# A change to a kernel

A Trainium2 kernel in raw Bass. Each change is traced through the code before it is run; then its result is given, and at the end why.

## The inputs

From the reference program:

~~~python
kernel_name = 'mk_flamingo_gated_d1_seqx_r2_9f6bb4'
~~~

The reference program's inputs, by name, type and shape:

~~~text
x: float32 [2, 2048, 512]
ctx_1024: float32 [2, 154, 512]
g_xattn: float32 [1]
g_ffn: float32 [1]
L0_xattn_wq: float32 [512, 1024]
L0_xattn_wk: float32 [512, 1024]
L0_xattn_wv: float32 [512, 1024]
L0_xattn_wo: float32 [1024, 512]
L0_xattn_bo: float32 [512]
L0_xattn_w1: float32 [512, 2048]
L0_xattn_b1: float32 [2048]
L0_xattn_w2: float32 [2048, 512]
L0_xattn_b2: float32 [512]
L0_xattn_ln1_g: float32 [512]
L0_xattn_ln1_b: float32 [512]
L0_xattn_ln2_g: float32 [512]
L0_xattn_ln2_b: float32 [512]
L0_ffn_Wg: float32 [8, 512]
L0_ffn_W1: float32 [8, 512, 2048]
L0_ffn_b1: float32 [8, 2048]
L0_ffn_W2: float32 [8, 2048, 512]
L0_ffn_b2: float32 [8, 512]
~~~

## The kernel

This version passes the check below. Parts that the changes do not touch are left out, as marked.

~~~python
from contextlib import ExitStack
import concourse.bass as bass
from concourse import mybir
F32 = mybir.dt.float32
F16 = mybir.dt.float16
I32 = mybir.dt.int32
U32 = mybir.dt.uint32
ALU = mybir.AluOpType
ACT = mybir.ActivationFunctionType
AX = mybir.AxisListType.X
P = 128
RSQRT_MAGIC = 1597463007.0
EPS = 1e-5
L2_FLOOR = 1e-24
WS = 256.0
XS = 64.0
HS = 32.0
QK_BACK = 1.0 / (WS * XS)
# ... lines 19 to 24 left out
        self.eng, self.sem, self.n = eng, sem, 0
# ... lines 26 to 28 left out
    def wait(self):
        if self.n:
            self.eng.wait_ge(self.sem, self.n)
# ... lines 32 to 36 left out
DENSE = 8
SLOTS = 32
# ... lines 39 to 48 stand in the diff
    return [(e[0], 0, int(e[1])) for e in order.split()]
# ... lines 50 to 66 left out
def turn_tiles(i):
    return [2 * (i % 2), 2 * (i % 2) + 1] if i < 4 else [0, 1, 2, 3]
# ... lines 69 to 71 left out
    at = {(DENSE - 1, s): [n] for n, s in enumerate((1, 3, 5, 8, 12, 14, 17, 19, 21, 25, 29))}
    at[DENSE, 3] = [11]
# ... lines 74 to 95 left out
def phase_events(g):
# ... lines 97 to 108 stand in the diff
        for j in range(4):
            put(6 * j + 3, ("Z", g - 1, j))
            put(6 * j + 6, ("H", g - 1, j))
# ... lines 112 to 125 stand in the diff
    if g == 4:
        put(26, ("s1", 0), ("ex", 0), ("s2", 0))
# ... lines 128 to 137 stand in the diff
        put(0, ("Y", 7, 0), ("Y", 7, 1))
# ... lines 139 to 143 left out
        put(9, ("H", 7, 1), ("L", 7, 0))
        put(10, ("H", 7, 2), ("L", 7, 1))
        put(11, ("H", 7, 3), ("L", 7, 2))
# ... lines 147 to 167 stand in the diff
            for n in range(4):
                put(10 + 10 * b + 2 * n, ("O", 2, b, n))
            put(20 + 11 * b, ("M", 2, b))
    if g >= DENSE + 3:
# ... lines 172 to 178 stand in the diff
            e = ITEMS[i + 2][0]
# ... lines 180 to 187 left out
def build(nc, t):
    x_d, ctx_d = t["x"], t["ctx_1024"]
    B, S, D = x_d.shape
    CTX = ctx_d.shape[1]
    INNER = t["L0_xattn_wq"].shape[1]
    MLP = t["L0_xattn_w1"].shape[1]
    E = t["L0_ffn_Wg"].shape[0]
    K = D // P
    CT = INNER // P
    FT = MLP // P
    HD = 64
    NT = B * S // P
    TB = S // P
    CHUNKS = NT // 4
    HALF = CHUNKS // 2
    TOPK = 256
    REST = CTX - P
    assert (D, INNER, MLP, E, B, CHUNKS, 4 * FT * 2) == (512, 1024, 2048, 8, 2, DENSE, 128)
# ... lines 206 to 211 stand in the diff
    def walk():
        for g in range(PHASES):
            for p in range(SLOTS):
                yield from PLAN[g][p]
# ... lines 216 to 221 stand in the diff
    for c in range(CHUNKS):
        for j in range(4):
            assert U["C", c, j] == U["B", c, j] + 1
    def batches(g):
        return (0, 1) if g < DENSE else ITEMS[g - DENSE][1]
    def tokens(g):
        return 4 * P if len(batches(g)) == 2 else 2 * P
    def x_half(g):
        if g < DENSE:
            return g % 2, 0
        i = g - DENSE
        return (i // 2, 2 * P * (i % 2)) if i < 4 else (i % 2, 0)
# ... lines 234 to 256 left out
    with ExitStack() as ctx:
        def sb(name, shape, dt=F32):
            return ctx.enter_context(nc.sbuf_tensor("sb_" + name, shape, dt))
        def sem(name):
            return ctx.enter_context(nc.semaphore(name))
        WQP = sb("wq_wp0", [P, 4 * 4096], F16)
        WP1 = sb("wp1", [P, 2 * 4096], F16)
# ... lines 264 to 268 left out
        wp = [[cols(WQP, 8192 + i * 4096, 4096, CT) for i in range(2)],
              [cols(WP1, i * 4096, 4096, CT) for i in range(2)]]
# ... lines 271 to 277 left out
        ARENA = sb("arena", [P, 4 * 2048])
        acc = [ARENA[:, i * 4096:i * 4096 + 2048].rearrange("p (j n) -> p j n", j=4) for i in range(2)]
        xnT = [[ARENA[:, i * 4096 + 2048 + h * 1024:i * 4096 + 3072 + h * 1024].bitcast(F16)
                .rearrange("p (k n) -> p k n", k=K) for h in range(2)] for i in range(2)]
# ... lines 282 to 284 left out
        QX = sb("qb_xh", [P, 3 * D])
        qb = QX[:, 0:2 * D].rearrange("p (h n) -> p h n", h=2)
        xh = QX[:, 2 * D:3 * D]
        xs = W2[:, 3 * 4096:4 * 4096].bitcast(F32).rearrange("p (j n) -> p j n", j=4)
        xn = sb("xn", [P, D])
        xT = sb("xT", [P, 2, K, P], F16)
        sq = sb("sq", [P, D])
        QREG = sb("qreg", [P, 2048])
        qn = QREG[:, 0:1024].rearrange("p (h n) -> p h n", h=2)
        qT = QREG[:, 1024:2048].bitcast(F16).rearrange("p (h c n) -> p h c n", h=2, c=CT)
        mT = W2[:, 0:4096].bitcast(F32).rearrange("p (b c n) -> p b c n", b=2, c=CT)
        HREG = sb("hreg", [P, 2048])
        gf = HREG[:, 0:1024].rearrange("p (i n) -> p i n", i=2)
        hT = HREG[:, 1024:2048].bitcast(F16).rearrange("p (i h n) -> p i h n", i=2, h=2)
# ... lines 299 to 309 left out
        ident = sb("ident", [P, P])
# ... lines 311 to 313 left out
        rows = sb("rows", [P, 6, D])
# ... lines 315 to 317 left out
        PV = sb("wg_vals", [P, D])
# ... lines 319 to 330 left out
        tile_id = sb("tile_id", [P, NT // B])
# ... lines 332 to 357 stand in the diff
        mw = [WQP[:, i * 4096:(i + 1) * 4096] for i in range(MW_RING)]
        def prob_of(b):
            return prob[:, b * TB:(b + 1) * TB, :]
# ... lines 361 to 363 left out
        py = ctx.enter_context(nc.psum_tensor("py", [P, 4, 512], F32))
        ph = ctx.enter_context(nc.psum_tensor("ph", [P, 2, 512], F32))
        pa = ctx.enter_context(nc.psum_tensor("pa", [P, 2, 512], F32))
        def bank_for(e):
            if e in PRO_FRONT:
                return ph[:, "GF".index(e[0]), :]
            return pa[:, U[e] % 2, :]
# ... lines 371 to 383 left out
        kv_done = sem("context_free")
        kv_sq = sem("k_squares_used")
        s_mz = sem("mT_zeroed")
        s_pool0 = sem("pool_consts")
# ... lines 388 to 397 left out
        xh_ready = sem("xh_ready")
        qb_ready = sem("qb_ready")
        xn_norm = sem("xn_normed")
        xn_ready = sem("xn_ready")
        acc_ready = sem("acc_ready")
        pe_aux = sem("pe_aux")
# ... lines 404 to 409 stand in the diff
        h_split = sem("h_split")
        s2_done = sem("s2_done")
# ... lines 412 to 415 left out
        dve = sem("dve_chain")
# ... lines 417 to 422 stand in the diff
        tk_oh = sem("topk_onehot")
# ... lines 424 to 428 left out
        s_g = [sem(f"gathered{q}") for q in range(4)]
        s_sc = [sem(f"scattered{q}") for q in range(4)]
        GATHERED, seen = {}, [0] * 4
# ... lines 432 to 477 left out
        KV = {e: n for n, e in enumerate(kv_list())}
# ... lines 479 to 487 left out
        def _(sp):
# ... lines 489 to 496 left out
            def load_dense(i):
                if i < DENSE_RING:
                    sp.wait_ge(kv_done, KV["t", i] + 1)
                else:
                    sp.wait_ge(dn_lo, i - DENSE_RING + 1)
# ... lines 502 to 509 stand in the diff
                w2s = W2_d[e, m * 2 * P:(m + 1) * 2 * P, :].rearrange("(f p) n -> p f n", p=P)
                sp.dma_start(raw_up(n), w1s).then_inc(s_mw[0][n % 2], 16)
                sp.dma_start(raw_down(n), w2s).then_inc(s_mw[1][n % 2], 16)
            for b in range(B):
                sp.dma_start(ctx_t[b], ctx_d[b, 0:P, :]).then_inc(s_ctx, 16)
# ... lines 515 to 552 left out
            def store_z(c, j):
                sp.wait_ge(z_ready, 4 * c + j + 1)
                at = row0(c % HALF, j)
                sp.dma_start(z_rows[c // HALF][at:at + P, :], z_slot(c, j)).then_inc(s_zst[j % 2], 16)
            def load_b2(i):
                if i >= 2:
                    sp.wait_ge(y_evac, EVAC[DENSE + i - 2, y_banks(DENSE + i - 2)[-1]])
                else:
# ... lines 561 to 566 stand in the diff
                if g >= DENSE:
                    load_b2(g - DENSE)
                for p in range(SLOTS):
# ... lines 570 to 572 left out
                                load_dense(i)
# ... lines 574 to 583 stand in the diff
            for q in range(4):
                sp.wait_ge(s_sc[q], 16 * SCATTERED[len(ITEMS)][q])
        @block.gpsimd
        def _(pool):
# ... lines 588 to 591 left out
            ch(pool.iota(tile_id[:, :], pattern=[[P, TB]], base=0, channel_multiplier=1,
                         allow_small_or_imprecise_dtypes=True))
            ch(pool.memset(below16[:, :], 1.0))
            pool.iota(iota16[:, :], pattern=[[1, TOPK]], base=0, channel_multiplier=0,
                      allow_small_or_imprecise_dtypes=True).then_inc(s_pool0, 1)
            ch.wait()
            pool.affine_select(out=ident[:, :], in_=ident[:, :], compare_op=ALU.not_equal, fill=1.0,
# ... lines 599 to 604 stand in the diff
                pool.memset(vctx[i], 0.0).then_inc(s_pool0, 1)
# ... lines 606 to 627 left out
            def gather(i):
                e, of = ITEMS[i]
                pool.wait_ge(tk_ids, max(LIST_AT[e, b] for b in of) + 1)
                for s in range(2):
                    pool.wait_ge(s_zst[s], 32 * (HALF if of == (0,) else CHUNKS))
                for n, q in enumerate(turn_tiles(i)):
                    if i < 2:
# ... lines 635 to 641 stand in the diff
                        in_offset=bass.IndirectOffsetOnAxis(ap=ids[:, e, at:at + 1], axis=0),
                        bounds_check=S - 1, oob_is_err=False).then_inc(s_g[q], 16)
            def scatter(i):
# ... lines 645 to 652 left out
                for n, (q, y) in enumerate(zip(turn_tiles(i), out_tiles(i))):
# ... lines 654 to 657 left out
                    pool.indirect_dma_start(
                        out=out_rows[:, :], out_offset=bass.IndirectOffsetOnAxis(ap=rows_out[:, e, at:at + 1], axis=0),
                        in_=y, in_offset=None, bounds_check=B * S - 1, oob_is_err=True,
                        compute_op=ALU.add).then_inc(s_sc[q], 16)
            def event(name, *i):
                if name == "N":
                    norm_affine(*i)
                elif name == "Q":
# ... lines 666 to 672 stand in the diff
            add_bo(0, 0)
            pool.wait_ge(pe_kv, KV["V", 2, 1] + 1)
# ... lines 675 to 687 left out
        def _(act):
# ... lines 689 to 711 left out
            def aux_hi(e, dst, scale=1.0):
                src = bank_for(e)
                act.wait_ge(pe_aux, U[e] + 1)
                if len(dst.shape) == 3:
                    src = src.rearrange("p (k n) -> p k n", k=dst.shape[1])
                act.activation(dst, src, ACT.Copy, scale=scale).then_inc(act_aux, 1)
# ... lines 718 to 722 left out
            def event(e):
# ... lines 724 to 726 left out
                elif name in ("B", "C"):
                    square(e, 8 * i[0] + 2 * i[1] + (name == "C"))
                elif name in ("D", "E"):
                    h = int(name == "E")
# ... lines 731 to 740 stand in the diff
                elif name == "v":
                    group_hi(i[0])
            def gelu(g, s):
                n, N = g * FT + s, tokens(g)
                act.wait_ge(h_ready, n + 1)
                if n >= 2:
                    act.wait_ge(h_split, n - 1)
                if g < DENSE:
                    act.activation(gf[:, s % 2, :], ph[:, s % 2, :], ACT.Gelu, bias=b1d[:, s:s + 1],
                                   scale=QK_BACK).then_inc(gelu_done, 1)
                else:
# ... lines 752 to 760 stand in the diff
                    act.wait_ge(h_ready, (CHUNKS - 1) * FT + 2 * m + 2)
# ... lines 762 to 768 stand in the diff
                    act.wait_ge(s2_done, (CHUNKS - 1) * FT + 2 * m + 2)
                act.wait_ge(s_mw[1][n % 2], 16 * (n // 2 + 1))
                act.activation(conv_down(n)[0], raw_down(n), ACT.Copy, scale=WS).then_inc(mw_hi, 1)
# ... lines 772 to 798 left out
        def _(v):
# ... lines 800 to 823 left out
            def aux_lo(e, hi, lo, scale=None):
                src = bank_for(e)
                v.wait_ge(act_aux, A[e] + 1)
                if scale is None:
                    TT(lo, bank(src, lo), hi, ALU.subtract).then_inc(aux_done, 1)
                else:
                    STT(lo, bank(src, lo), scale, hi, ALU.mult, ALU.subtract).then_inc(aux_done, 1)
# ... lines 831 to 874 left out
            def add_attention(e):
# ... lines 876 to 893 left out
                for k in range(3):
                    ch.wait()
                    ch(TS(w, y, a2, y, ALU.mult, ALU.mult))
                    ch.wait()
# ... lines 898 to 903 stand in the diff
# ... lines 904 to 924 left out
            def softmax(b):
# ... lines 926 to 929 left out
# ... lines 930 to 974 stand in the diff
                b = e[1]
# ... lines 976 to 1008 stand in the diff
            def one_hots(e, b, n4):
                at = LIST_AT[e, b]
                if n4 == 0 and at:
                    v.wait_ge(pe_aux, U[LISTS[at - 1]] + 1)
# ... lines 1013 to 1028 left out
            def event(e):
# ... lines 1030 to 1058 left out
                elif name == "Z":
# ... lines 1060 to 1065 stand in the diff
                    v.wait_ge(pe_aux, U[e] + 1)
                    v.tensor_copy(logit[:, 4 * i[0] + i[1], :], bank_for(e)[:, 0:E]).then_inc(aux_done, 1)
                elif name == "s1":
                    shifted(*i)
                elif name == "s2":
# ... lines 1071 to 1078 stand in the diff
                    positions(e)
                elif name == "O":
# ... lines 1081 to 1102 stand in the diff
                hi, lo = conv_up(n)
                STT(lo, raw_up(n), WS, hi, ALU.mult, ALU.subtract).then_inc(mw_lo, 1)
# ... lines 1105 to 1140 left out
            def constants():
# ... lines 1142 to 1148 left out
                v.tensor_copy(b1m[:, :], py[:, n % 4, 0:E * FT]).then_inc(kv_done, 1)
                v.wait_ge(pe_kv, n + 2)
                v.tensor_copy(b1d[:, :], py[:, (n + 1) % 4, 0:FT]).then_inc(kv_done, 1)
                v.wait_ge(pe_kv, n + 3)
# ... lines 1153 to 1162 stand in the diff
                if name == "t":
# ... lines 1164 to 1174 left out
                elif name == "V":
                    for h in range(2):
                        v.wait_ge(pe_kv, KV[name, i, h] + 1)
                        n = slice(h * 512, (h + 1) * 512)
                        src = bank_of("V", i, h)
# ... lines 1180 to 1186 stand in the diff
                elif name == "m":
                    v.wait_ge(pe_kv, KV[name, i] + 1)
                    v.wait_ge(s_mz, 1)
                    b, h = i // 2, i % 2
                    src = bank_of("m", i).rearrange("p (c n) -> p c n", c=4)
# ... lines 1192 to 1239 left out
        def _(pe):
# ... lines 1241 to 1245 left out
            def transposes(src, out):
                for k in range(K):
                    n = tr(out[:, k * P:(k + 1) * P], src[:, k * P:(k + 1) * P], ident[:, :])
                n.then_inc(pe_aux, 1)
            def split_product(out, lhs, rhs, n):
                for k in range(n):
                    for i, (a, b) in enumerate(PASSES):
                        x = mm(out, lhs(a, k), rhs(b, k), start=(k == 0 and i == 0), stop=(k == n - 1 and i == 2))
                return x
# ... lines 1255 to 1286 left out
            def event(e):
# ... lines 1288 to 1293 left out
                elif i[1]:
                    pe.wait_ge(aux_done, U[name, 0, i[1] - 1] + 1)
                if name == "A":
                    pe.wait_ge(xh_ready, 4 * i[0] + i[1] + 1)
# ... lines 1298 to 1313 stand in the diff
                elif name == "H":
                    pe.wait_ge(z_ready, 4 * i[0] + i[1] + 1)
                    transposes(z_slot(*i), out)
                elif name == "L":
                    pe.wait_ge(aux_done, U["H", *i] + 1)
                    src = zT_slot(*i)
                    for k in range(K):
                        x = mm(out[:, 0:E], src[:, k, :], wgT[:, k, :], start=(k == 0), stop=(k == K - 1))
                    x.then_inc(pe_aux, 1)
                elif name == "pt":
                    pe.wait_ge(tk_prob, i[0] + 1)
# ... lines 1325 to 1342 stand in the diff
                    mm(out[:, 256:256 + E], ones16[:, :], mt[:, 0, n, :], start=(n == 0), stop=(n == TB - 1))
                mm(out[:, 0:256], below16[:, :], mk.rearrange("p g c -> p (g c)"), start=True, stop=False,
                   skip_group_check=True)
                pre4 = out[:, 0:256].rearrange("p (g t e) -> p g t e", g=2, t=TB)
                for n in range(TB - 1):
                    x = mm(pre4[:, :, n + 1:TB, :], ones16[:, :],
                           mt[:, :, n:n + 1, :].broadcast_to([P, 2, TB - 1 - n, E]),
                           start=False, stop=(n == TB - 2), skip_group_check=True)
                x.then_inc(pe_aux, 1)
# ... lines 1352 to 1415 left out
            for g in range(PHASES):
                for p in range(SLOTS):
                    f = p // 2
                    if p % 2 == 0 and f + 1 < FT:
# ... lines 1420 to 1429 stand in the diff
                    for e in PLAN[g][p]:
# ... lines 1431 to 1451 left out
~~~

## The check

Each version is built for the chip and then run in the instruction-level simulator with its race detector on. The run must end, and the outputs must be finite and agree with the reference within bounds. A version can fail by a data race, a semaphore race, a deadlock, NaN or inf, wrong values, a read of memory that it has not written, or a refusal by the build. The simulator fills memory that was never written with NaN and refuses most reads of bytes that still belong to an earlier tile. The race detector takes semaphore waits and drains, with what follows from them, as order. Queue order serves between TensorE's matmuls and transposes, except in the row-tile case below; on another engine it does not order a compute instruction's write after an earlier compute instruction's read, whatever the distance. It also counts as data races, when nothing orders them, two engines on one PSUM bank and 32-partition quadrant, reads included; two matmuls from different row tiles of one tiling mode into one bank and quadrant; and two Pool instructions in which different Q7 cores both read or both write the same 16 partitions, the cores being counted from each operand's start partition. A wait on an engine's compute instruction covers its earlier compute instructions. Most reads of SBUF or PSUM bytes last written under another tensor's name are refused, padding included.

## Change 1, to the kernel above

~~~diff
--- before.py
+++ after.py
@@ -39,10 +39,10 @@
 ITEMS = [(0, (0,)), (1, (0,)), (0, (1,)), (1, (1,))] + [(e, (0, 1)) for e in range(2, 8)]
 PHASES = DENSE + len(ITEMS)
 GROUPS = 8
-STEPS = 15
-TOP_BITS = 2 * STEPS
-AUX = {"A", "B", "C", "D", "E", "F", "G", "H", "L", "pt", "k", "tt", "cp", "M", "T"}
-AUX_ACT = {"A", "B", "C", "D", "E", "G", "T"}
+STEPS = 8
+AUX = {"A", "B", "C", "D", "E", "F", "G", "H", "L", "pt", "k", "tt", "cp", "M"}
+AUX_ACT = {"A", "B", "C", "D", "E", "G"}
+START = (0, 5, 10, 16)
 def first_front():
     order = ("A0 N1 Q1 B0 C0 D0 E0 A1 N2 B1 C1 F0 Q2 D1 E1 A2 N3 B2 C2 G0 F1 Q3 D2 E2 A3 "
              "B3 C3 G1 F2 D3 E3 G2 F3 G3")
@@ -97,12 +97,14 @@
     at = [[] for _ in range(SLOTS)]
     def put(p, *events):
         at[p] += events
-    if 5 <= g < DENSE:
-        for n, p in enumerate((5, 10, 16, 22, 28, 31) if g < DENSE - 1 else (0, 2, 4)):
-            put(p, ("k", 0, 6 * (g - 5) + n))
+    if g in (5, 6):
+        for n, p in enumerate((5, 11, 17, 22)):
+            put(p - 2, ("kc", 0, 4 * (g - 5) + n))
+            put(p, ("k", 0, 4 * (g - 5) + n))
     if g == DENSE - 1:
-        put(8, ("tt", 0))
-        put(10, ("cp", 0))
+        put(3, ("th", 0))
+        put(6, ("tt", 0))
+        put(8, ("cp", 0))
     if 1 <= g < DENSE:
         put(1, *[("Y", g - 1, j) for j in range(4)])
         put(3, ("y", g - 1))
@@ -112,14 +114,14 @@
             put(6 * j + 7, ("L", g - 1, j))
     if g + 1 < DENSE:
         for j in range(4):
-            b = 6 * j
-            for off, name in ((0 if j else 1, "A"), (1 if j else 2, "B"), (2, "C"), (5, "D"), (5, "E"), (7, "F"), (10, "G")):
+            b = START[j]
+            for off, name in ((0, "a"), (2, "B"), (2, "C"), (4, "d"), (8, "F"), (11, "g")):
                 put(b + off, (name, g + 1, j))
             if j < 3:
-                put(b + 3, ("N", g + 1, j + 1), ("Q", g + 1, j + 1))
+                put(START[j + 1] - 3, ("N", g + 1, j + 1), ("Q", g + 1, j + 1))
     if g + 2 < DENSE:
         for j in range(4):
-            put((12, 18, 24, 28)[j], ("R", g + 2, j))
+            put((12, 17, 22, 28)[j], ("R", g + 2, j))
         put(28, ("S", g + 2))
         put(29, ("s", g + 2), ("N", g + 2, 0))
         put(31, ("Q", g + 2, 0))
@@ -128,10 +130,10 @@
         put(28, ("pt", 0))
     if g == DENSE - 1:
         for n in range(4):
-            put(11 + n, ("O", 0, 0, n))
-            put(15 + n, ("O", 1, 0, n))
-        put(16, ("M", 0, 0), ("g", 0))
-        put(20, ("M", 1, 0), ("g", 1))
+            put(9 + n, ("O", 0, 0, n))
+            put(14 + n, ("O", 1, 0, n))
+        put(14, ("M", 0, 0), ("gather", 0))
+        put(19, ("M", 1, 0), ("gather", 1))
         for n, p in enumerate((23, 24, 27, 28)):
             put(p, ("T", n // 2, n))
     if g == DENSE:
@@ -147,21 +149,22 @@
         put(12, ("L", 7, 3), ("s1", 1), ("ex", 1), ("s2", 1))
         put(14, ("pt", 1))
     for k in range(STEPS):
-        s = 17 + 2 * k
-        if g == DENSE + s // SLOTS:
-            put(s % SLOTS, ("k", 1, k))
+        for s, name in ((20 + 3 * k, "kc"), (22 + 3 * k, "k")):
+            if g == DENSE + s // SLOTS:
+                put(s % SLOTS, (name, 1, k))
     if g == DENSE + 1:
-        put(15, ("tt", 1))
-        put(17, ("cp", 1))
+        put(11, ("th", 1))
+        put(13, ("tt", 1))
+        put(15, ("cp", 1))
         put(18, ("O", 0, 1, 0), ("O", 0, 1, 1))
         put(19, ("O", 0, 1, 2), ("O", 0, 1, 3))
-        put(22, ("M", 0, 1), ("g", 2))
+        put(22, ("M", 0, 1), ("gather", 2))
         put(28, ("T", 2, 0))
         put(29, ("T", 2, 1))
     if g == DENSE + 2:
         for n in range(4):
             put(n, ("O", 1, 1, n))
-        put(6, ("M", 1, 1), ("g", 3))
+        put(6, ("M", 1, 1), ("gather", 3))
         put(17, ("T", 3, 2))
         put(19, ("T", 3, 3))
         for b in range(2):
@@ -172,7 +175,7 @@
         i = g - DENSE
         e = ITEMS[i][0]
         if i + 1 < len(ITEMS):
-            put(0, ("g", i + 1))
+            put(0, ("gather", i + 1))
             for q in range(4):
                 put(13 + 3 * q, ("T", i + 1, q))
         if i >= 3 and i + 2 < len(ITEMS):
@@ -206,6 +209,8 @@
     x_rows = x_d.rearrange("b s d -> (b s) d")
     out_rows = t["out"].rearrange("b s d -> (b s) d")
     z_rows = [nc.dram_tensor(f"z_scratch{b}", (S, D), F32, kind="Internal").ap() for b in range(B)]
+    prob_rows = [nc.dram_tensor(f"prob_scratch{b}", (P, P), F32, kind="Internal").ap() for b in range(B)]
+    wp_rows = nc.dram_tensor("wp_scratch", (P, 8192), F16, kind="Internal").ap()
     W1_d, W2_d = t["L0_ffn_W1"], t["L0_ffn_W2"]
     PRO = prologue_schedule()
     PLAN = [phase_events(g) for g in range(PHASES)]
@@ -216,6 +221,7 @@
     AUX_ORDER = [e for e in PRO if e[0] in AUX] + [e for e in walk() if e[0] in AUX]
     U = {e: n for n, e in enumerate(AUX_ORDER)}
     A = {e: n for n, e in enumerate(e for e in AUX_ORDER if e[0] in AUX_ACT)}
+    TURN = {e[1:]: n for n, e in enumerate(e for e in walk() if e[0] == "T")}
     PRO_FRONT = {("F", 0, j) for j in range(4)} | {("G", 0, j) for j in range(4)}
     LISTS = [e for e in walk() if e[0] == "M"]
     LIST_AT = {e[1:]: n for n, e in enumerate(LISTS)}
@@ -332,26 +338,29 @@
         logit = sb("logit", [P, NT, E])
         prob = sb("prob", [P, NT, E])
         smx = sb("smx", [P, 2, TB])
-        thr = sb("thr", [P, 15], I32)
+        steps = sb("steps", [P, STEPS], I32)
+        bits = sb("bits", [P, 4], I32)
         need = sb("need", [P, E])
         ids = sb("ids", [P, E, 4], U32)
         rows_out = sb("rows_out", [P, E, 4], U32)
         gs = sb("gs", [P, E, 4])
         lists = sb("lists", [P, 2, 2])
-        same = sb("same", [P, P])
-        counts = sb("counts", [P, 3])
+        same16 = sb("same16", [P, P], F16)
+        enough = sb("enough", [P, 2], F16)
+        count = sb("count", [P, 1])
+        trash = sb("trash", [P, 2], F16)
         pos = b1raw[:, :, :].rearrange("p i n -> p (i n)")[:, 0:NT * E]
         vals = PV[:, 0:384].bitcast(F16).rearrange("p (c v) -> p c v", v=3)
-        wp0f = WQP[:, 8192:16384].bitcast(F32)
-        scratch = [wp0f[:, 0:3 * D], QX[:, :]]
-        probT = [w[:, 0:P] for w in scratch]
-        thrT = [w[:, P:2 * P] for w in scratch]
-        reach = [w[:, 256:448].bitcast(F16).rearrange("p (q n) -> p q n", q=3) for w in scratch]
-        masks = [w[:, 448:576].bitcast(F16).rearrange("p (g c) -> p g c", g=2) for w in scratch]
-        pre = [w[:, 576:832].rearrange("p (g c) -> p g c", g=2) for w in scratch]
-        sel = [w[:, 832:960] for w in scratch]
-        eqs = [w[:, 960:1088] for w in scratch]
-        ps = [w[:, 1088:1216] for w in scratch]
+        wp1f = WP1[:, :].bitcast(F32)
+        rep = [wp1f[:, 0:2048], rows[:, 2:6, :].rearrange("p i n -> p (i n)")]
+        thrT = QX[:, 0:128]
+        masks = QX[:, 128:256].bitcast(F16).rearrange("p (g c) -> p g c", g=2)
+        pre = QX[:, 256:512].rearrange("p (g c) -> p g c", g=2)
+        sel, eqs, ps = (QX[:, 512 + i * P:640 + i * P] for i in range(3))
+        x_parts = WP1[:, 4096:5120]
+        q_parts = WP1[:, 5120:7168]
+        n_parts = WP1[:, 7168:8192]
+        t_parts = xT[:, :, :, :].rearrange("p h k n -> p (h k n)")
         onehot = QREG[:, :].bitcast(F16).rearrange("p (i n) -> p i n", i=TB)
         zg = xin
         mraw = [WP1[:, i * 4096:(i + 1) * 4096].bitcast(F32) for i in range(2)]
@@ -404,6 +413,12 @@
         act_aux = sem("act_aux")
         aux_done = sem("aux_done")
         sq_used = sem("sq_used")
+        x_hi, x_lo, s_xT = sem("x_high"), sem("x_split"), sem("x_turned")
+        q_hi, q_lo, s_qT = sem("q_high"), sem("q_split"), sem("q_turned")
+        n_hi, n_lo, s_nT = sem("xn_high"), sem("xn_split"), sem("xn_turned")
+        t_hi, t_lo, s_tT = sem("token_high"), sem("token_split"), sem("token_turned")
+        s_wst = sem("wp1_stored")
+        s_wld = sem("wp1_loaded")
         h_ready = sem("h_ready")
         gelu_done = sem("gelu_done")
         h_high = sem("h_high")
@@ -417,6 +432,8 @@
         tk_sub = sem("topk_shifted")
         tk_exp = sem("topk_exp")
         tk_prob = sem("topk_prob")
+        s_pst = [sem(f"topk_stored{b}") for b in range(B)]
+        s_rep = [sem(f"topk_spread{b}") for b in range(B)]
         tk_cnt = sem("topk_counts")
         tk_thr = sem("topk_threshold")
         tk_pos = sem("topk_positions")
@@ -502,8 +519,11 @@
                 sp.dma_start(dense_view(i), dense[i][0]).then_inc(s_dn[i % DENSE_RING], 16)
             def load_group(n):
                 e, m, _ = CONV[n]
-                if n < 2:
-                    sp.wait_ge(aux_done, U["F", CHUNKS - 1, 3] + 1)
+                if n == 0:
+                    sp.wait_ge(tk_cnt, STEPS)
+                elif n == 1:
+                    for s in (s_xT, s_qT, s_nT):
+                        sp.wait_ge(s, 16 * 4 * (CHUNKS - 1))
                 else:
                     sp.wait_ge(mw_lo, 2 * n - 2)
                 w1s = W1_d[e, :, m * 2 * P:(m + 1) * 2 * P].rearrange("(k p) n -> p k n", p=P)
@@ -561,6 +581,40 @@
                     sp.wait_ge(xh_ready, 4 * CHUNKS)
                 e = ITEMS[i][0]
                 sp.dma_start(mb2[i % 2], t["L0_ffn_b2"][e:e + 1, :].broadcast_to([P, D])).then_inc(s_mb2[i % 2], 16)
+            def turn_x(c, j):
+                n, before = 4 * (c - 1) + j, 4 * c + j - 1
+                sp.wait_ge(x_lo, n + 1)
+                sp.wait_ge(pe_aux, U["C", before // 4, before % 4] + 1)
+                sp.dma_start_transpose(out=xT[:, :, :, :].rearrange("p h k n -> p (h k) n"), in_=x_parts).then_inc(s_xT, 16)
+            def turn_q(c, j):
+                n, before = 4 * (c - 1) + j, 4 * c + j - 1
+                sp.wait_ge(q_lo, n + 1)
+                sp.wait_ge(pe_aux, U["F", before // 4, before % 4] + 1)
+                sp.dma_start_transpose(out=qT[:, :, :, :].rearrange("p h c n -> p (h c) n"), in_=q_parts).then_inc(s_qT, 16)
+            def both_parts(buf):
+                return ARENA[:, buf * 4096 + 2048:buf * 4096 + 4096].bitcast(F16).rearrange("p (k n) -> p k n", k=2 * K)
+            def turn_xn(c, j):
+                sp.wait_ge(n_lo, 4 * (c - 1) + j + 1)
+                if c >= 2:
+                    sp.wait_ge(h_ready, FT * (c - 1))
+                sp.dma_start_transpose(out=both_parts(c % 2)[:, :, j * P:(j + 1) * P], in_=n_parts).then_inc(s_nT, 16)
+            def turn_tokens(i, q):
+                buf, at = x_half(DENSE + i)
+                at += P * turn_tiles(i).index(q)
+                sp.wait_ge(t_lo, TURN[i, q] + 1)
+                sp.wait_ge(h_ready, FT * max(g + 1 for g in range(DENSE + i) if x_half(g)[0] == buf and
+                                             (g < DENSE or at - P < x_half(g)[1] + tokens(g) and x_half(g)[1] <= at)))
+                sp.dma_start_transpose(out=both_parts(buf)[:, :, at:at + P], in_=t_parts).then_inc(s_tT, 16)
+            def spread(b):
+                sp.wait_ge(aux_done, U["pt", b] + 1)
+                sp.dma_start(prob_rows[b], rep[b][:, 0:P]).then_inc(s_pst[b], 16)
+                sp.wait_ge(s_pst[b], 16)
+                by_expert = prob_rows[b].rearrange("(t e) n -> e t n", e=E)
+                for c in range(P // E):
+                    sp.dma_start(rep[b][c * E:(c + 1) * E, :].rearrange("p (t n) -> p t n", t=TB),
+                                 by_expert).then_inc(s_rep[b], 16)
+            sp.wait_ge(kv_done, KV["W", B * CT - 1] + 1)
+            sp.dma_start(wp_rows, WP1[:, :]).then_inc(s_wst, 16)
             for g in range(PHASES):
                 if 1 <= g <= DENSE:
                     store_xa(g - 1)
@@ -574,10 +628,24 @@
                     for name, *i in PLAN[g][p]:
                         if name == "Z":
                             store_z(*i)
+                        if name == "a":
+                            turn_x(*i)
+                        if name == "d":
+                            turn_q(*i)
+                        if name == "g":
+                            turn_xn(*i)
+                        if name == "T":
+                            turn_tokens(*i)
+                        if name == "pt":
+                            spread(*i)
                         if name == "F" and i[0] + 1 < CHUNKS:
                             load_x(i[0] + 1, i[1])
                         if name == "v" and i[0] + 2 < len(CONV):
                             load_group(i[0] + 2)
+                if g == HALF - 2:
+                    sp.wait_ge(s_wst, 16)
+                    sp.wait_ge(pe_aux, U["F", HALF - 1, 3] + 1)
+                    sp.dma_start(WQP[:, 8192:16384], wp_rows).then_inc(s_wld, 16)
                 if g == DENSE - 2:
                     load_group(0)
                     load_group(1)
@@ -599,6 +667,8 @@
                                base=0, pattern=[[-1, P]], channel_multiplier=1).then_inc(s_pool0, 1)
             pool.affine_select(out=below16[:, :], in_=below16[:, :], compare_op=ALU.is_gt, fill=0.0,
                                base=0, pattern=[[1, P]], channel_multiplier=-1).then_inc(s_pool0, 1)
+            pool.iota(bits[:, 3:4], pattern=[[0, 1]], base=0, channel_multiplier=1,
+                      allow_small_or_imprecise_dtypes=True).then_inc(s_pool0, 1)
             pool.iota(xh[:, 0:P].bitcast(I32), pattern=[[1, P]], base=P, channel_multiplier=-1,
                       allow_small_or_imprecise_dtypes=True).then_inc(s_pool0, 1)
             for i in (2, 3):
@@ -635,7 +705,7 @@
                         pool.wait_ge(x_used, 4 * CHUNKS)
                     else:
                         before = max(k for k in range(i) if q in turn_tiles(k))
-                        pool.wait_ge(aux_done, U["T", before, q] + 1)
+                        pool.wait_ge(t_lo, TURN[before, q] + 1)
                     at = 2 * of[0] + n
                     pool.indirect_dma_start(
                         out=zg[:, q, :], out_offset=None, in_=z_rows[at // 2][:, :],
@@ -666,7 +736,7 @@
                     add_bo(*i)
                 elif name == "F":
                     x1_affine(*i)
-                elif name == "g":
+                elif name == "gather":
                     gather(*i)
             pool.wait_ge(s_crow, 2)
             norm_affine(0, 0)
@@ -731,10 +801,31 @@
                     aux_hi(e, qT[:, 0, 4 * h:4 * h + 4, :])
                 elif name == "G":
                     aux_hi(e, xnT[i[0] % 2][0][:, :, i[1] * P:(i[1] + 1) * P])
+                elif name == "a":
+                    n = 4 * i[0] + i[1] - 4
+                    act.wait_ge(xh_ready, n + 5)
+                    act.wait_ge(s_xT if n else s_wst, 16 * max(n, 1))
+                    act.activation(x_parts[:, 0:D], xh, ACT.Copy).then_inc(x_hi, 1)
+                elif name == "d":
+                    n = 4 * i[0] + i[1] - 4
+                    act.wait_ge(aux_done, U["C", *i] + 1)
+                    act.wait_ge(s_qT if n else s_wst, 16 * max(n, 1))
+                    act.activation(q_parts[:, 0:INNER], QREG[:, 0:INNER], ACT.Copy).then_inc(q_hi, 1)
+                elif name == "g":
+                    n = 4 * i[0] + i[1] - 4
+                    act.wait_ge(xn_ready, n + 5)
+                    act.wait_ge(s_nT if n else s_wst, 16 * max(n, 1))
+                    act.activation(n_parts[:, 0:D], xn[:, :], ACT.Copy).then_inc(n_hi, 1)
                 elif name == "T":
-                    buf, at = x_half(DENSE + i[0])
-                    at += P * turn_tiles(i[0]).index(i[1])
-                    aux_hi(e, xnT[buf][0][:, :, at:at + P], scale=XS)
+                    n = TURN[tuple(i)]
+                    act.wait_ge(s_g[i[1]], GATHERED[tuple(i)])
+                    if n:
+                        act.wait_ge(s_tT, 16 * n)
+                    else:
+                        act.wait_ge(s_xT, 16 * 4 * (CHUNKS - 1))
+                    if n == 4:
+                        act.wait_ge(pe_aux, U["L", CHUNKS - 1, 3] + 1)
+                    act.activation(t_parts[:, 0:D], zg[:, i[1], :], ACT.Copy, scale=XS).then_inc(t_hi, 1)
                 elif name == "ex":
                     act.wait_ge(tk_sub, i[0] + 1)
                     act.activation(prob_of(i[0]), prob_of(i[0]), ACT.Exp).then_inc(tk_exp, 1)
@@ -752,9 +843,10 @@
                     bias = b1m_of(ITEMS[g - DENSE][0], f_of(g, s))
                     act.activation(gf[:, s % 2, 0:N], ph[:, s % 2, 0:N], ACT.Gelu_apprx_tanh, bias=bias,
                                    scale=QK_BACK).then_inc(gelu_done, 1)
-                    act.wait_ge(gelu_done, n + 1)
+                act.wait_ge(gelu_done, n + 1)
+                if n >= 2:
                     act.wait_ge(s2_done, n - 1)
-                    act.activation(hT[:, s % 2, 0, 0:N], gf[:, s % 2, 0:N], ACT.Copy, scale=HS).then_inc(h_high, 1)
+                act.activation(hT[:, s % 2, 0, 0:N], gf[:, s % 2, 0:N], ACT.Copy, scale=HS).then_inc(h_high, 1)
             def group_hi(n):
                 e, m, r = CONV[n]
                 if r is None:
@@ -762,7 +854,7 @@
                 elif r >= MW_RING:
                     act.wait_ge(s2_done, RING_END[r - MW_RING])
                 elif r >= 2:
-                    act.wait_ge(tk_pos, 1)
+                    act.wait_ge(pe_aux, U["F", CHUNKS - 1, 3] + 1)
                 act.wait_ge(s_mw[0][n % 2], 16 * (n // 2 + 1))
                 act.activation(conv_up(n)[0], raw_up(n), ACT.Copy, scale=WS).then_inc(mw_hi, 1)
                 if r is None:
@@ -898,6 +990,21 @@
                     ch(TS(stat[:, 7, 0:1] if k == 2 else y, w, 1.5, y, ALU.add, ALU.mult))
                 ch.wait()
                 TS(xn[:, :], x1, mv2[:, 0:1], stat[:, 7, 0:1], ALU.subtract, ALU.mult).then_inc(xn_norm, 1)
+            def x_part(c, j):
+                n = 4 * (c - 1) + j
+                v.wait_ge(x_hi, n + 1)
+                TT(x_parts[:, D:2 * D], xh, x_parts[:, 0:D], ALU.subtract).then_inc(x_lo, 1)
+            def q_part(c, j):
+                n = 4 * (c - 1) + j
+                v.wait_ge(q_hi, n + 1)
+                TT(q_parts[:, INNER:2 * INNER], QREG[:, 0:INNER], q_parts[:, 0:INNER], ALU.subtract).then_inc(q_lo, 1)
+            def xn_part(c, j):
+                n = 4 * (c - 1) + j
+                v.wait_ge(n_hi, n + 1)
+                TT(n_parts[:, D:2 * D], xn[:, :], n_parts[:, 0:D], ALU.subtract).then_inc(n_lo, 1)
+            def token_part(i, q):
+                v.wait_ge(t_hi, TURN[i, q] + 1)
+                STT(t_parts[:, D:2 * D], zg[:, q, :], XS, t_parts[:, 0:D], ALU.mult, ALU.subtract).then_inc(t_lo, 1)
             def y_stats(c, j):
                 v.wait_ge(y_evac, EVAC[c, j])
                 ch(v.bn_stats(st[:, j, :], acc[c % 2][:, j, :]))
@@ -930,45 +1037,37 @@
                 ch.wait()
                 TT(prob_of(b), prob_of(b), smx[:, 0, :].unsqueeze(2).broadcast_to([P, TB, E]),
                    ALU.mult).then_inc(tk_prob, 1)
-            T, half = thr[:, 0:1], thr[:, 1:3]
-            cand, add, step, taken = (thr[:, 3 * i:3 * i + 3] for i in range(1, 5))
-            def compare(b):
-                for q in range(3):
-                    n = TS(reach[b][:, q, :], probT[b], cand.bitcast(F32)[:, q:q + 1], None, ALU.is_ge,
-                           ALU.add, accum_out=counts[:, q:q + 1])
-                n.then_inc(tk_cnt, 1)
-                ch(TS(add, add, 2, None, ALU.logical_shift_right))
+            T, cand, taken = (bits[:, i:i + 1] for i in range(3))
+            def shift_of(k):
+                return 4 * (STEPS - 1 - k)
+            def compare(b, k):
+                if k == 0:
+                    v.wait_ge(s_rep[b], 16 * (P // E))
+                ch.wait()
+                ch(TS(trash[:, 0:1].broadcast_to([P, TB * P]), rep[b], (cand if k else steps[:, 0:1]).bitcast(F32), None,
+                      ALU.is_ge, ALU.add, accum_out=count[:, :]))
+                ch.wait()
+                TS(enough[:, 0:1], count[:, :], float(TOPK), None, ALU.is_ge).then_inc(tk_cnt, 1)
             def start_search(e):
                 b = e[1]
-                low = 1 << (TOP_BITS - 2)
+                v.wait_ge(pe_aux, U[e] + 1)
+                if b:
+                    v.wait_ge(xn_ready, 4 * CHUNKS)
+                    v.wait_ge(acc_ready, 4 * CHUNKS)
+                else:
+                    v.wait_ge(s_wst, 16)
                 ch(v.memset(T, 0))
-                for i in range(3):
-                    ch(v.memset(cand[:, i:i + 1], (i + 1) * low))
-                    ch(v.memset(step[:, i:i + 1], (1, 3, 1)[i] * low))
-                    ch(v.memset(add[:, i:i + 1], (i + 1) * low))
-                v.wait_ge(pe_aux, U[e] + 1)
-                v.tensor_copy(probT[b], bank_for(e)[:, 0:P]).then_inc(aux_done, 1)
-                v.wait_ge(aux_done, U[e] + 1)
-                ch.wait()
-                compare(b)
+                v.tensor_copy(rep[b][:, 0:P], bank_for(e)[:, 0:P]).then_inc(aux_done, 1)
             def search_step(e):
                 _, b, k = e
                 v.wait_ge(pe_aux, U[e] + 1)
-                STT(taken, bank_for(e)[:, 0:3], float(TOPK), step, ALU.is_ge, ALU.mult).then_inc(aux_done, 1)
+                TS(taken, bank_for(e)[:, 0:1], -1.0, float(1 << shift_of(k)), ALU.add, ALU.mult).then_inc(aux_done, 1)
                 v.wait_ge(aux_done, U[e] + 1)
                 ch.wait()
-                ch(TT(half[:, 0:1], taken[:, 0:1], taken[:, 1:2], ALU.bitwise_xor))
-                ch(TT(half[:, 1:2], taken[:, 2:3], T, ALU.bitwise_xor))
-                ch(TS(step, step, 2, None, ALU.logical_shift_right))
-                ch.wait()
-                ch(TT(T, half[:, 0:1], half[:, 1:2], ALU.bitwise_xor))
+                ch(TT(T, T, taken, ALU.bitwise_or))
                 ch.wait()
                 if k + 1 < STEPS:
-                    ch(TT(cand, add, T.broadcast_to([P, 3]), ALU.bitwise_or))
-                    ch.wait()
-                    compare(b)
-                else:
-                    v.tensor_copy(thrT[b], T.bitcast(F32).broadcast_to([P, P])).then_inc(tk_thr, 1)
+                    ch(TT(cand, T, steps[:, k + 1:k + 2], ALU.bitwise_or))
             def by_tile(a):
                 return a.rearrange("p (t e) -> p t e", t=TB)
             def mark(e):
@@ -976,33 +1075,33 @@
                 cs = slice(b * TB * E, (b + 1) * TB * E)
                 v.wait_ge(pe_aux, U[e] + 1)
                 T3 = by_tile(bank_for(e)[:, 0:P])
-                TT(by_tile(masks[b][:, 0, :]), prob_of(b), T3, ALU.is_gt)
-                TT(by_tile(masks[b][:, 1, :]), prob_of(b), T3, ALU.is_equal).then_inc(aux_done, 1)
+                TT(by_tile(masks[:, 0, :]), prob_of(b), T3, ALU.is_gt)
+                TT(by_tile(masks[:, 1, :]), prob_of(b), T3, ALU.is_equal).then_inc(aux_done, 1)
                 ch(v.tensor_copy(by_tile(vals[:, cs, 0]), tile_id[:, :].unsqueeze(2).broadcast_to([P, TB, E])))
-                ch(TS(ps[b], prob_of(b).rearrange("p t e -> p (t e)"), 2.0 ** 14, None, ALU.mult))
-                ch.wait()
-                ch(v.tensor_copy(vals[:, cs, 1], ps[b]))
-                ch.wait()
-                ch(TT(vals[:, cs, 2], ps[b], vals[:, cs, 1], ALU.subtract))
+                ch(TS(ps, prob_of(b).rearrange("p t e -> p (t e)"), 2.0 ** 14, None, ALU.mult))
+                ch.wait()
+                ch(v.tensor_copy(vals[:, cs, 1], ps))
+                ch.wait()
+                ch(TT(vals[:, cs, 2], ps, vals[:, cs, 1], ALU.subtract))
             def positions(e):
                 b = e[1]
                 cs = slice(b * TB * E, (b + 1) * TB * E)
                 v.wait_ge(pe_aux, U[e] + 1)
                 src = bank_for(e)
                 ch(TS(need[:, :], src[:, 256:256 + E], -1.0, float(TOPK), ALU.mult, ALU.add))
-                v.tensor_copy(pre[b], src[:, 0:256].rearrange("p (g c) -> p g c", g=2)).then_inc(aux_done, 1)
+                v.tensor_copy(pre, src[:, 0:256].rearrange("p (g c) -> p g c", g=2)).then_inc(aux_done, 1)
                 v.wait_ge(aux_done, U[e] + 1)
                 ch.wait()
                 need3 = need[:, :].unsqueeze(1).broadcast_to([P, TB, E])
-                ch(TT(by_tile(eqs[b]), by_tile(pre[b][:, 1, :]), need3, ALU.is_lt))
-                ch(TT(by_tile(pos[:, cs]), by_tile(pre[b][:, 1, :]), need3, ALU.min))
-                ch.wait()
-                ch(TT(eqs[b], eqs[b], masks[b][:, 1, :], ALU.mult))
-                ch(TT(pos[:, cs], pos[:, cs], pre[b][:, 0, :], ALU.add))
-                ch.wait()
-                ch(TT(sel[b], eqs[b], masks[b][:, 0, :], ALU.add))
-                ch.wait()
-                ch(STT(pos[:, cs], pos[:, cs], 1.0, sel[b], ALU.add, ALU.mult))
+                ch(TT(by_tile(eqs), by_tile(pre[:, 1, :]), need3, ALU.is_lt))
+                ch(TT(by_tile(pos[:, cs]), by_tile(pre[:, 1, :]), need3, ALU.min))
+                ch.wait()
+                ch(TT(eqs, eqs, masks[:, 1, :], ALU.mult))
+                ch(TT(pos[:, cs], pos[:, cs], pre[:, 0, :], ALU.add))
+                ch.wait()
+                ch(TT(sel, eqs, masks[:, 0, :], ALU.add))
+                ch.wait()
+                ch(STT(pos[:, cs], pos[:, cs], 1.0, sel, ALU.add, ALU.mult))
                 ch.wait()
                 TS(pos[:, cs], pos[:, cs], -1.0, None, ALU.add).then_inc(tk_pos, 1)
                 v.wait_ge(tk_pos, b + 1)
@@ -1060,6 +1159,8 @@
                     make_z(*i)
                 elif name == "H":
                     v.wait_ge(pe_aux, U[e] + 1)
+                    if tuple(i) == (CHUNKS - 1, 1):
+                        v.wait_ge(s_tT, 16 * TURN[1, 3] + 16)
                     dst = zT_slot(*i)
                     v.tensor_copy(dst, bank(bank_for(e), dst)).then_inc(aux_done, 1)
                 elif name == "L":
@@ -1071,8 +1172,12 @@
                     softmax(*i)
                 elif name == "pt":
                     start_search(e)
+                elif name == "kc":
+                    compare(*i)
                 elif name == "k":
                     search_step(e)
+                elif name == "th":
+                    v.tensor_copy(thrT, T.bitcast(F32).broadcast_to([P, P])).then_inc(tk_thr, 1)
                 elif name == "tt":
                     mark(e)
                 elif name == "cp":
@@ -1081,22 +1186,19 @@
                     one_hots(*i)
                 elif name == "M":
                     lists_out(e)
+                elif name == "a":
+                    x_part(*i)
+                elif name == "d":
+                    q_part(*i)
+                elif name == "g":
+                    xn_part(*i)
                 elif name == "T":
-                    buf, at = x_half(DENSE + i[0])
-                    at += P * turn_tiles(i[0]).index(i[1])
-                    aux_lo(e, *(xnT[buf][k][:, :, at:at + P] for k in range(2)), scale=XS)
+                    token_part(*i)
                 elif name == "v":
                     group_lo(*i)
             def split_hidden(g, s):
                 n, i, N = g * FT + s, s % 2, tokens(g)
-                if g < DENSE:
-                    v.wait_ge(gelu_done, n + 1)
-                    if n >= 2:
-                        v.wait_ge(s2_done, n - 1)
-                    ch(TS(hT[:, i, 0, :], gf[:, i, :], HS, None, ALU.mult))
-                    ch.wait()
-                else:
-                    v.wait_ge(h_high, n - DENSE * FT + 1)
+                v.wait_ge(h_high, n + 1)
                 STT(hT[:, i, 1, 0:N], gf[:, i, 0:N], HS, hT[:, i, 0, 0:N], ALU.mult, ALU.subtract).then_inc(h_split, 1)
             def group_lo(n):
                 v.wait_ge(mw_hi, 2 * n + 1)
@@ -1153,10 +1255,17 @@
                 v.tensor_copy(wgT[:, :, :],
                               py[:, (n + 2) % 4, 0:K * E].rearrange("p (k e) -> p k e", k=K)).then_inc(kv_done, 1)
                 mod = xh[:, 0:P].bitcast(I32)
-                v.wait_ge(s_pool0, 4)
+                v.wait_ge(s_pool0, 5)
                 ch(TS(mod, mod, E - 1, None, ALU.bitwise_and))
                 ch.wait()
-                ch(TS(same[:, :], mod, 0.0, None, ALU.is_equal))
+                ch(TS(same16[:, :], mod, 0.0, None, ALU.is_equal))
+                ch(TS(bits[:, 0:1], bits[:, 3:4], 3, None, ALU.logical_shift_right))
+                ch.wait()
+                ch(TS(bits[:, 1:2], bits[:, 0:1], 7, None, ALU.min))
+                ch.wait()
+                for k in range(STEPS):
+                    ch(TS(steps[:, k:k + 1], bits[:, int(k == 0):int(k == 0) + 1], shift_of(k), None, ALU.logical_shift_left))
+                ch.wait()
             def kv_piece(name, i):
                 def bank_of(*e):
                     return py[:, KV[e] % 4, :]
@@ -1180,7 +1289,7 @@
                         if i < 2:
                             TS(vctx[i][:, n], src, QK_BACK, None, ALU.mult).then_inc(kv_done, 1)
                         else:
-                            v.wait_ge(s_pool0, 6)
+                            v.wait_ge(s_pool0, 7)
                             TS(vctx[2][0:REST, n], src[0:REST, :], QK_BACK, None, ALU.mult)
                             TS(vctx[3][32:32 + REST, n], src[32:32 + REST, :], QK_BACK, None,
                                ALU.mult).then_inc(kv_done, 1)
@@ -1298,16 +1407,23 @@
                     transposes(xh, out)
                 elif name in ("B", "C"):
                     h = int(name == "C")
-                    pe.wait_ge(aux_done, U["A", *i] + 1)
+                    if i[0]:
+                        pe.wait_ge(s_xT, 16 * (4 * i[0] + i[1] - 3))
+                    else:
+                        pe.wait_ge(aux_done, U["A", *i] + 1)
                     split_product(out, lambda a, k: xT[:, a, k, :],
                                   lambda b, k: wq[b][:, k, h * 512:(h + 1) * 512], K).then_inc(pe_aux, 1)
                 elif name in ("D", "E"):
                     pe.wait_ge(aux_done, U["C", *i] + 1)
                     transposes(qn[:, int(name == "E"), :], out)
                 elif name == "F":
-                    pe.wait_ge(aux_done, U["E", *i] + 1)
-                    split_product(out, lambda a, k: qT[:, a, k, :],
-                                  lambda b, k: wp[i[0] // HALF][b][:, k, :], CT).then_inc(pe_aux, 1)
+                    if i[0]:
+                        pe.wait_ge(s_qT, 16 * (4 * i[0] + i[1] - 3))
+                    else:
+                        pe.wait_ge(aux_done, U["E", *i] + 1)
+                    if i[0] == HALF:
+                        pe.wait_ge(s_wld, 16)
+                    split_product(out, lambda a, k: qT[:, a, k, :], lambda b, k: wp[0][b][:, k, :], CT).then_inc(pe_aux, 1)
                 elif name == "G":
                     pe.wait_ge(xn_ready, 4 * i[0] + i[1] + 1)
                     transposes(xn, out)
@@ -1325,18 +1441,15 @@
                     tr(out[:, 0:P], prob_of(i[0]).rearrange("p t e -> p (t e)"), ident[:, :]).then_inc(pe_aux, 1)
                 elif name == "k":
                     pe.wait_ge(tk_cnt, i[0] * STEPS + i[1] + 1)
-                    mm(out[:, 0:3], same[:, :], counts[:, :], start=True, stop=True).then_inc(pe_aux, 1)
+                    mm(out[:, 0:1], same16[:, :], enough[:, 0:1], start=True, stop=True).then_inc(pe_aux, 1)
                 elif name == "tt":
                     pe.wait_ge(tk_thr, i[0] + 1)
-                    tr(out[:, 0:P], thrT[i[0]], ident[:, :]).then_inc(pe_aux, 1)
+                    tr(out[:, 0:P], thrT, ident[:, :]).then_inc(pe_aux, 1)
                 elif name == "cp":
                     pe.wait_ge(aux_done, U["tt", i[0]] + 1)
-                    ranks(out, masks[i[0]])
+                    ranks(out, masks)
                 elif name == "M":
                     one_list(e, out)
-                elif name == "T":
-                    pe.wait_ge(s_g[i[1]], GATHERED[tuple(i)])
-                    transposes(zg[:, i[1], :], out)
             def ranks(out, mk):
                 mt = mk.rearrange("p g (t e) -> p g t e", t=TB)
                 for n in range(TB):
@@ -1420,10 +1533,10 @@
                         hidden(g, f + 1)
                     elif p % 2 == 0 and g + 1 < PHASES:
                         if g + 1 < DENSE:
-                            pe.wait_ge(aux_done, U["G", g + 1, 3] + 1)
+                            pe.wait_ge(s_nT, 16 * 4 * (g + 1))
                         else:
                             i = g + 1 - DENSE
-                            pe.wait_ge(aux_done, U["T", i, turn_tiles(i)[-1]] + 1)
+                            pe.wait_ge(s_tT, 16 * TURN[i, turn_tiles(i)[-1]] + 16)
                         hidden(g + 1, 0)
                     if p % 2 == 1:
                         down(g, f)
~~~

### Trace

1. Hunks in diff order.
 - `STEPS` becomes 8, T leaves `AUX`, and `START` is added.
 - Slots move: R/N/Q, kc/k, th/tt/cp, a/B/C/d/F/g, and the O/M/gather group.
 - DRAM scratch `prob_rows` and `wp_rows` is added, plus the map `TURN`.
 - New SBUF: `steps`, `bits`, `same16`, `enough`, `count`, `trash`. `rep` overlays WP1 and `rows[2:6]`; top-k scratch moves to QX; the `*_parts` lie in WP1 and xT.
 - New semaphores: x/q/n/t hi, lo and turned, `s_wst`, `s_wld`, `s_pst`, `s_rep`.
 - SP gains DMA transposes, `spread`, and a WP1 store and reload. `load_group` gets new waits.
 - Pool gets an iota for `bits` and a changed gather wait.
 - ACT gets a/d/g/T copies, a dense hT high part, and a new `group_hi` wait.
 - DVE gets the low parts, a nibble search, and an extra wait at H(7,1).
 - PE waits on the turned semaphores.

2. Search values. `bits[:,0]` is partition>>3, so 0..15, and `bits[:,1]` is min(.,7). Step 0 shifts by 28, giving at most 0x70000000, a positive fp32. Step 1 shifts by 24 and step 7 by 0. `same16` sums `enough` over partitions equal mod 8, which are the 16 candidates of one expert. `taken` = (sum-1)*2^shift. A softmax value is at most 0x3f800000, so the top nibble is at most 3. Sixteen values per step in steps 1 to 7 cover the 28 bits below that nibble, so the arithmetic is sound.

3. Are `count` and `enough` overwritten too early? The TS that reads `count` increments `tk_cnt`. PE waits for it and increments `pe_aux`, and `search_step` waits for that before the next kc. Closed. `load_group(0)` waits `tk_cnt` 8, and kc7 of batch 0 sits in phase 6 slot 20, before the end of phase 6 on SP.

4. `spread`: 16 DMAs of 16 give 256, and `compare` waits 16*(128/8)=256. The store out of `rep` is waited on (`s_pst` 16) before the loads overwrite it. The WP1 half used by `rep[0]` is released by `s_wst`. The wait covers the writers.

5. WP1 reload. The store follows the `kv_done` wait on W 15. The reload at the end of phase 2 waits F(3,3), and F of chunk 4 waits `s_wld` 16. All F events now read `wp[0]`. The order holds.

6. Part buffers. `x_parts` for n=0 waits `s_wst` 16 and for n=1 `s_xT` 16; the last trip, n=27, waits 432. Each transpose waits its low part, and the low part waits the high part, so one is in flight at a time. `turn_x` waits C of the tile before and `turn_q` waits F of the tile before. SP alone issues the transposes, so the corruption the Trainium skill describes in "DMA: Bandwidth & Descriptors", for transposes on two descriptor streams, does not arise. Does `group_hi(0)` overwrite wq before C(7,3) has read it? ACT's own d(7,3) waited `aux_done` of C(7,3). Closed. Waits inside `norm_affine` are left out.

7. Token transposes. `walk()` gives the T order: phase 7 slots 23, 24, 27, 28 carry T(0,0), T(0,1), T(1,2), T(1,3), so `TURN` is 0..3. In `turn_tokens(0,0)` `x_half(8)` is (0,0). `range(8)` with buffer 0 has g=6 as its largest, so the wait is `h_ready` 16*7=112. T(0,1) has at=128 and the same 112. PE reaches that in phase 6. Both pass.

8. `turn_tokens(1,2)`: `x_half(9)` has i=1, giving (1//2, 256*1) = (0,256). `turn_tiles(1)` is [2,3], so index 0 and at=256. The generator runs over range(9). For g=8: `x_half(8)` = (0,0), and `tokens(8)` = 256 because `ITEMS[0][1]` is (0,). The test `at - P < x_half(g)[1] + tokens(g)` is 128 < 256, true, and `x_half(g)[1] <= at` is 0 <= 256, true. So g=8 counts although its columns 0..255 do not meet 256..383. The wait is `h_ready` >= 16*9 = 144. For T(1,3), at=384: 256 < 256 is false, so 112.

9. When does `h_ready` reach 144? Hidden block s of phase g is number 16g+s, so 144 needs hidden(8,15). PE issues `hidden(g, f + 1)` at even slots, so hidden(8,15) comes in phase 8 slot 28. SP meanwhile stands at phase 7 slot 27, with T(1,2) and T(1,3) not yet issued. Can PE get to slot 28 of phase 8 without SP?

10. PE enters phase 8 after `s_tT` >= 16*TURN[0,1]+16 = 32, met by T(0,0) and T(0,1). In phase 8, slot 9 holds H(7,1) and slot 10 holds H(7,2). DVE's H(7,1) now executes `v.wait_ge(s_tT, 16 * TURN[1, 3] + 16)`, which is 64. Only 32 have arrived, as the third and fourth transposes sit behind SP's wait of step 8. DVE therefore stops before it increments `aux_done` for H(7,1).

11. PE at L(7,1), slot 10, runs `pe.wait_ge(aux_done, U["H", *i] + 1)` for H(7,1) and stops. By then it has issued at most about hidden(8,6), so `h_ready` stays near 135. DVE also owns `split_hidden`, so no further h parts appear either. Could another engine raise `h_ready` or `s_tT`? `h_ready` follows PE's hidden blocks, and `s_tT` is incremented only by SP's `turn_tokens`. The cycle is closed: SP waits on PE, PE on DVE, DVE on SP. It depends on no timing.

12. Remaining places. `group_hi` for ring slots 2 and 3 now waits F(7,3), which matches the scratch leaving WQP. The dense `gelu` waits `s2_done` n-1 for n>=2, and `split_hidden` waits `h_high` n+1, with one increment per block in both modes. The gather's `t_lo` wait covers the ACT and DVE reads of zg. No fault appears there in the printed lines.

13. Weighing: nothing printed in phases 0 to 6 is open. The `h_ready` 144 wait in `turn_tokens(1,2)` together with the `s_tT` 64 wait at H(7,1) stops the kernel on every schedule, before any output is complete. The forecast is a hang in phase 8, near slot 9.

Verdict before the run: it deadlocks (chance of passing: 4 in 100).

### Result

The version was refused by the build.

~~~text
AssertionError: TensorScalarPtr output 0 (sb_trash): the access pattern [[2, 128], [0, 2048]] ([step, count] pairs, steps in elements) names some elements more than once. No semaphore wait can go between two writes of one instruction, and bass does not define which of them stays (an accumulating DMA loses additions). Name each element once, or split the instruction into several, each waiting for the one before to complete.
  line 890, in build: @block.vector
  line 1338, in _: event(e)
  line 1176, in event: compare(*i)
  line 1047, in compare: ch(TS(trash[:, 0:1].broadcast_to([P, TB * P]), rep[b], (cand if k else steps[:, 0:1]).bitcast(F32), None,
~~~

## Trying a fix

The message refuses `sb_trash` as output of the `TensorScalarPtr` in `compare`: `[0, 2048]` names one element 2048 times in each of 128 partitions. The change's `trash[:, 0:1].broadcast_to([P, TB * P])` does that. A repair needs distinct output elements without assuming spare SBUF. Batch 0's `logit` half holds 256 F16 columns; "pt" follows softmax, and later "L" events write the other half, so it is likely free. Eight waited pieces of 256 columns, with eight partial counts summed, then cover 2048. Steps 8 and 9 also hold: `at - P` makes T(1,2) wait for 144. ACT's T(1,3) then blocks on `s_tT`, ahead of the phase 8 GELUs that 144 needs, and T(3,2) repeats this in phase 10. Plain `at` tests the real overlap.

~~~diff
--- before.py
+++ after.py
@@ -348,6 +348,6 @@
         same16 = sb("same16", [P, P], F16)
         enough = sb("enough", [P, 2], F16)
-        count = sb("count", [P, 1])
-        trash = sb("trash", [P, 2], F16)
+        count = sb("count", [P, 9])
+        trash = logit[:, 0:TB, :].rearrange("p t e -> p (t e)").bitcast(F16)
         pos = b1raw[:, :, :].rearrange("p i n -> p (i n)")[:, 0:NT * E]
         vals = PV[:, 0:384].bitcast(F16).rearrange("p (c v) -> p c v", v=3)
@@ -604,5 +604,5 @@
                 sp.wait_ge(t_lo, TURN[i, q] + 1)
                 sp.wait_ge(h_ready, FT * max(g + 1 for g in range(DENSE + i) if x_half(g)[0] == buf and
-                                             (g < DENSE or at - P < x_half(g)[1] + tokens(g) and x_half(g)[1] <= at)))
+                                             (g < DENSE or at < x_half(g)[1] + tokens(g) and x_half(g)[1] <= at)))
                 sp.dma_start_transpose(out=both_parts(buf)[:, :, at:at + P], in_=t_parts).then_inc(s_tT, 16)
             def spread(b):
@@ -1045,8 +1045,12 @@
                     v.wait_ge(s_rep[b], 16 * (P // E))
                 ch.wait()
-                ch(TS(trash[:, 0:1].broadcast_to([P, TB * P]), rep[b], (cand if k else steps[:, 0:1]).bitcast(F32), None,
-                      ALU.is_ge, ALU.add, accum_out=count[:, :]))
-                ch.wait()
-                TS(enough[:, 0:1], count[:, :], float(TOPK), None, ALU.is_ge).then_inc(tk_cnt, 1)
+                for q in range(8):
+                    ch(TS(trash[:, 0:256], rep[b][:, q * 256:(q + 1) * 256],
+                          (cand if k else steps[:, 0:1]).bitcast(F32), None,
+                          ALU.is_ge, ALU.add, accum_out=count[:, q:q + 1]))
+                    ch.wait()
+                ch(TS(trash[:, 0:8], count[:, 0:8], 1.0, None, ALU.mult, ALU.add, accum_out=count[:, 8:9]))
+                ch.wait()
+                TS(enough[:, 0:1], count[:, 8:9], float(TOPK), None, ALU.is_ge).then_inc(tk_cnt, 1)
             def start_search(e):
                 b = e[1]
~~~

Each output element is now named once per instruction, waits separate reuses of the scratch, and partial counts up to 256 are exact in F16. T(1,2) waits for 112 and T(3,2) for 128, both reached without the blocked phases. New risks are a left-out reader of batch 0's `logit`, the view's bitcast after its rearrange, and 32 more bytes for `count`. The many new DMA transposes and their waits have never run, so a further hidden fault remains quite possible. Chance of passing: 60 in 100.

The patched version deadlocked.

~~~text
DeadlockException: Deadlock detected!
simulate(): machine quiescent with 46 timeline(s) still parked — deadlock:
  core 0 I-1059: parked on SemWait { wait: SyncWait { sync_type: semaphore, id: 134, ant_name: Some("q_made"), wait_mode: sem_ge_imm, wait_value: Some(7), wait_reg: None }, receive_overhead_ns: 35 }
  core 0 I-1061: parked on DeviceAcquire { device: Engine { engine: Pool, component: WAIT_STAGE }, role: OTHER, parts: DeviceParts { mask: 65535, mode: 0 } }
  core 0 I-1063: parked on DeviceAcquire { device: Engine { engine: Pool, component: WAIT_STAGE }, role: OTHER, parts: DeviceParts { mask: 65535, mode: 0 } }
  core 0 I-1065: parked on DeviceAcquire { device: Engine { engine: Pool, component: WAIT_STAGE }, role: OTHER, parts: DeviceParts { mask: 65535, mode: 0 } }
[cut]
~~~

### A second try, on top of the first

The first try cleared the build refusal; a deadlock that it hid now shows. The list is cut, but Pool's `I-1059` waits for `q_made` 7, and other Pool instructions sit behind it. The wait's line is left out; likely `add_bo(1, 2)` waits for its tile's q, number 4 + 2 + 1. The change puts Q(1,2) at slot 7, before F(1,0) at 8; before, F stood at 7 and Q at 9. DVE's own Q(1,2) makes that q and likely waits for `xn_norm` 5, which DVE itself posts only at F(1,0). A repair must put Q(1,2) after F(1,0) and before F(1,2). Moving Q alone to two slots after N gives 4, 9 and 15 and keeps N early for a.

~~~diff
--- before.py
+++ after.py
@@ -119,5 +119,6 @@
                 put(b + off, (name, g + 1, j))
             if j < 3:
-                put(START[j + 1] - 3, ("N", g + 1, j + 1), ("Q", g + 1, j + 1))
+                put(START[j + 1] - 3, ("N", g + 1, j + 1))
+                put(START[j + 1] - 1, ("Q", g + 1, j + 1))
     if g + 2 < DENSE:
         for j in range(4):
~~~

DVE now issues F(1,0) at slot 8 before Q(1,2) at 9, so Q(1,2) can finish and DVE reaches g(1,0) and C(1,2). Q(1,3) at 15 follows F(1,1), on which g(1,1) at 16 depends, and precedes F(1,2) at 18. The same order holds in every dense phase that runs these events. The wait's owner is inferred, and the later phases, the 16-way search and the token transposes have still not run, so a race or another stall may follow. Chance of passing: 57 in 100.

The patched version passed the check.

The run confirms that the build accepts the operands and that no stall or race remains in the check; the version was not run on a chip. The patch cures both faults. It gives up the single long comparison, for eight waited ones and a sum, and Q's place beside N. The change from `at - P` to `at` was never tested alone. The tries guessed at left-out lines: that `logit` is free, which Pool instruction waits for `q_made`, and what DVE's Q(1,2) waits for.

## Why change 1 failed

The rule that decides the first fault is the message's own: one compute instruction may name each output element once, because no wait can go between its writes. The skill's page "DMA: Bandwidth & Descriptors" says the same for a DMA destination and allows a repeated source; for a compute output the rule rests on the message. Before the change `compare` wrote `reach[b][:, q, :]`, a full row of 128 distinct elements for each comparison, so the discarded result had room.

The second fault was hidden by the first. An engine works through its events in plan order. An event must therefore not wait, directly or through another engine, for what its own engine posts only at a later event, as DVE's Q(1,2) likely does for its F(1,0). Before the change F(1,0), at slot 7, stood ahead of Q(1,2), at slot 9, on DVE and on Pool. That the wait belongs to `add_bo` is inferred from left-out lines, but moving Q alone ended the observed deadlock.

On a chip. The build refuses this version, so no program exists and nothing reaches a chip.

The trace in hindsight. Step 3 is the place for the build's refusal. It asked whether `count` and `enough` were overwritten too early and passed over the first operand of the `TS` that writes `count`. Step 1 had named `trash`, but no step tested it as an output. The trace silently took a broadcast to be as legal for a destination as for a source.

Step 1 also noted that slots moved, yet no step compared the order of Q and F on DVE with what Q waits for. So step 13's claim that nothing printed in phases 0 to 6 is open is false twice: `kc` first stands in phase 5, and the version with the first patch stalled at `q_made` 7, by inference the count for tile (1,2), whose Q event is in phase 0, as is F(1,0).

Step 6 says one transpose is in flight at a time. The waits show that only for each part buffer; the x, q and n transposes have separate semaphores. Its conclusion holds because SP alone issues them.

The wait for 144 in steps 8 and 9 recounts correctly, but steps 10 and 11 and step 13's forecast place the stop wrongly. ACT's T(1,3), at slot 28 of phase 7, waits `s_tT` for 16*3 = 48 while only 32 would have arrived. DVE's `token_part(1,3)` then waits for `t_hi` 4, so DVE never reaches H(7,1), and the figure of about 135 has no support. The printed lines still point to a hang from phase 7 on, but no run reached it: the build stopped first, then the stall in phase 0. The patched version does not have that wait on phase 8.

To carry over. When a change adds or alters an instruction's output operand, expand its access pattern into step and count pairs, also where the output is discarded and only the accumulator is kept. A `broadcast_to` on a destination gives step 0 with a count above 1, which the build's message here refuses. When a change moves events in a shared plan, list each engine's new order and follow every wait across engines for a cycle.
